# A change to a kernel

A Trainium2 kernel in raw Bass. Each change is traced through the code before it is run; then its result is given, and at the end why.

## The inputs

From the reference program:

~~~python
kernel_name = 'mk_metaformer_d1_conv_nchw384_r4_fc019b'
~~~

The reference program's inputs, by name, type and shape:

~~~text
x: float32 [1, 96, 48, 48]
L0_conv_w_qkv: float32 [288, 96]
L0_conv_b_qkv: float32 [288]
L0_conv_w_dw: float32 [288, 1, 3, 3]
L0_conv_b_dw: float32 [288]
L0_conv_w_proj: float32 [96, 96]
L0_conv_b_proj: float32 [96]
L0_conv_temperature: float32 [8, 1, 1]
L0_conv_a1: float32 [1]
L0_conv_a2: float32 [1]
L0_conv_a3: float32 [1]
L0_conv_a4: float32 [1]
L0_ffn_gate_w: float32 [96, 4]
L0_ffn_gate_b: float32 [4]
L0_ffn_w1: float32 [4, 96, 384]
L0_ffn_b1: float32 [4, 384]
L0_ffn_w2: float32 [4, 384, 96]
L0_ffn_b2: float32 [4, 96]
~~~

## The kernel

This version passes the check below. Parts that the changes do not touch are left out, as marked.

~~~python
import concourse.bass as bass
from concourse import mybir
from contextlib import ExitStack
F32 = mybir.dt.float32
F32R = mybir.dt.float32r
BF16 = mybir.dt.bfloat16
I32 = mybir.dt.int32
ALU = mybir.AluOpType
ACT = mybir.ActivationFunctionType
AX = mybir.AxisListType
C = 96
C1 = C + 1
IMG = 48
TOK = IMG * IMG
POOL = IMG // 2
PIX = POOL * POOL
PAD = POOL + 2
HEADS = 8
DH = C // HEADS
KEEP = (DH // 2, DH * 2 // 3, DH * 3 // 4, DH * 4 // 5)
CUTS = tuple(sorted(set(KEEP)))
NK = len(CUTS)
E = 4
HID = 4 * C
HT = HID // 128
NH = E * HT
BR = 5
BPX = BR * POOL
BLOCKS = (BPX,) * 4 + (PIX - 4 * BPX,)
NB = len(BLOCKS)
PH = 4
CH = PH * BPX
NT = NB * PH
NPAIR = NH // 2
LAG = 2
HB = 3
BANK = 512
HP = PIX // 2
TB = PIX // C
COLS = NB * CH
XW = C + E
P_QKV = 0
P_PROJ = P_QKV + 3 * C
P_PG = P_PROJ + C
P_PN = P_PG + E
P_GATE = P_PN + C1
P_DW = P_GATE + E
P_BDW = P_DW + 27
P_TEMP = P_BDW + 3
P_A = P_TEMP + 1
P_B2 = P_A + 4
P_END = P_B2 + E
K_ID = 0
K_BLK = K_ID + 128
K_THR = K_BLK + C
K_CEN = K_THR + DH * DH
K_GTHR = K_CEN + C
K_BG = K_GTHR + E * E
K_END = K_BG + E
S_RSQ = 0
S_NEG = S_RSQ + NT
S_EPS1 = S_NEG + NT
S_EPS2 = S_EPS1 + NT
S_GUARD = S_EPS2 + NT
S_END = S_GUARD + 1
LN1_GROUPS = (0, PH, 2 * PH, NT)
XT_PIECES = (0, 4, 8, 14, NT)
Q, K, V = 0, 1, 2
QKV_ORDER = ((Q, 0), (K, 0), (V, 0), (Q, 1), (K, 1), (V, 1), (Q, 2), (Q, 3), (K, 2), (Q, 4), (K, 3), (K, 4),
             (V, 2), (V, 3), (V, 4))
QKV_BANKS = (0, 1, 2, 6, 7)
QK_TURNS = {Q: (1, 2), K: (0, 5)}
XG_FIRST = 12
V_EARLY = 5
WHOLE = (0, 1, 2, 3)
KEPT = 4
R_MAGIC = 1596536000.0
R_C0 = 1.6056
R_K = 0.375 ** 0.5
IDLE_START = 18
def projected(g, c):
    return QKV_ORDER.index((g, c)) + 1
def owner(k):
    return ((0, 1, 2, 0) if k < 3 * PH else (1, 1, 2, 2))[k % PH]
def owner2(k):
    return (0, 1, 2, 0)[k % PH]
def owned(k, who, of):
    return sum(of(i) == who for i in range(k + 1))
def splits(n):
    return sum(i not in WHOLE for i in range(n + 1))
def finished(q):
    return tuple(e for e in range(E) if (HT * e + HT - 1) // 2 == q)
def build(nc, x, xt, par, b1, w1, w2, const, scratch, out):
    ctx = ExitStack()
    with ctx:
        def sb(name, shape, dt=F32):
            return ctx.enter_context(nc.sbuf_tensor(name, shape, dt))
        def sem(name):
            return ctx.enter_context(nc.semaphore(name))
        psum = ctx.enter_context(nc.psum_tensor("psum", [128, 8 * BANK], F32))
        def bank(b, rows=C, cols=BANK, at=0):
            return psum[0:rows, b * BANK + at:b * BANK + at + cols]
        xs = sb("xs", [C, COLS])
        pars = sb("pars", [C1, P_END])
        cst = sb("cst", [128, K_END])
        ident = cst[:, K_ID:K_ID + 128]
# ... lines 107 to 117 left out
        g1 = sb("g1", [C, E])
# ... lines 119 to 126 left out
        qkc = sb("qkc", [C, 2 * PIX])
        qkt = sb("qkt", [C, 2 * PIX])
        vc = sb("vc", [C, PIX])
        nbias = sb("nbias", [C, 1])
        warm = sb("warm", [C, 1])
        sqj = sb("sqj", [C, PIX])
        ssq = sb("ssq", [C, 3])
        rn = {n: sb("rn_" + n, [C, 2]) for n in ("v", "nv", "s", "t", "u", "y", "z", "w", "r")}
        rkc = sb("rkc", [C, 1])
        aw = sb("aw", [C, NK])
        rblk = sb("rblk", [C, C])
        sc_blk = sb("sc_blk", [C, C])
        sc = sb("sc", [C, DH])
        nmax = sb("nmax", [C, 1])
        ex = sb("ex", [C, DH])
        dif = sb("dif", [C, DH * DH])
# ... lines 143 to 152 left out
        gs = sb("gs", [BPX, NT * E])
        gm = sb("gm", [BPX, NT])
        gth = sb("gth", [BPX, NT * E])
# ... lines 156 to 162 left out
        gate_t = sb("gate_t", [NT * E, BPX])
        gb = sb("gb", [C, (NB - 1) * E * CH])
        hf = sb("hf", [128, HB * 2 * CH])
        h_hi = sb("h_hi", [128, HB * 2 * CH], F32R)
        h_lo = sb("h_lo", [128, HB * 2 * CH], F32R)
        y0 = pooled
        xt_in = [sem(f"xt_in{i}") for i in range(len(XT_PIECES) - 1)]
        x_in, par_in, ident_in, cst_in, w1_in, w2_in = (
            sem(n) for n in ("x_in", "par_in", "ident_in", "cst_in", "w1_in", "w2_in"))
# ... lines 172 to 174 left out
        g1_done, g1_copied, g2_done, g2_copied = (sem(n) for n in ("g1_done", "g1_copied", "g2_done", "g2_copied"))
# ... lines 176 to 179 left out
        turned, xn_ready = sem("turned"), sem("xn_ready")
        qkv_done, pool_done = sem("qkv_done"), sem("pool_done")
        vconv_done, v_half = sem("vconv_done"), sem("v_half")
        kconv_done, k_ready, q_first, q_tap, v_first, v_tap = (
            sem(n) for n in ("kconv_done", "k_ready", "q_first", "q_tap", "v_first", "v_tap"))
        aw_copied, aw_set = sem("aw_copied"), sem("aw_set")
        q_squared, k_squared, rk_done, spread_done = (
            sem(n) for n in ("q_squared", "k_squared", "rk_done", "spread_done"))
        qkt_done, qkt_copied, qt_copied, score_done = (
            sem(n) for n in ("qkt_done", "qkt_copied", "qt_copied", "score_done"))
        nmax_done, exp_done, att_ready, att_turned, att_copied = (
            sem(n) for n in ("nmax_done", "exp_done", "att_ready", "att_turned", "att_copied"))
        xg_done = sem("xg_done")
# ... lines 193 to 199 left out
        gs_done, tanh_done, gate_done, gate_turned, gate_copied, gate_out = (
            sem(n) for n in ("gs_done", "tanh_done", "gate_done", "gate_turned", "gate_copied", "gate_out"))
        gb_in = [sem(f"gb_in{c}") for c in range(NB)]
        l1_done, gelu_done, h_split, l2_done = (sem(n) for n in ("l1_done", "gelu_done", "h_split", "l2_done"))
        y0_done, kept_gated, y_gated = sem("y0_done"), sem("kept_gated"), sem("y_gated")
        acc = [sem(f"acc{c}") for c in range(NB)]
        out_done = sem("out_done")
        block = ctx.enter_context(nc.Block())
# ... lines 208 to 218 left out
        def half(ap, b, base=0):
            return ap[:, base + b * HP:base + (b + 1) * HP]
        def cols(ap, c, n=CH):
            return ap[:, c * n:(c + 1) * n]
        def phases(ap, c):
            return ap.rearrange("p (y n) -> p y n", y=PH)[:, :, 0:BLOCKS[c]]
        def block_of(ap, c):
            return phases(cols(ap, c), c)
        def out_of(b, c, rows=C):
            return phases(bank(b, rows, CH), c)
# ... lines 229 to 231 left out
        def pair_of(ap, n):
            return cols(ap, n % HB, 2 * CH).rearrange("p (j y n) -> p j y n", j=2, y=PH)[:, :, :, 0:BLOCKS[n // NPAIR]]
# ... lines 234 to 237 left out
        def turn_bank(c):
            return (3, 5)[c % 2]
# ... lines 240 to 248 left out
        def _(sp):
            for i, (a, b) in enumerate(zip(XT_PIECES, XT_PIECES[1:])):
                sp.dma_start(xte[:, a * C:b * C], xt[:, a * C:b * C]).then_inc(xt_in[i], 16)
            sp.dma_start(xs[:, :], x).then_inc(x_in, 16)
            sp.dma_start(w1s[0:C, :].rearrange("p (e h) -> p e h", e=E),
                         w1.rearrange("e d h -> d e h")).then_inc(w1_in, 16)
            sp.dma_start(w1s[C:C1, :], b1).then_inc(w1_in, 16)
            sp.dma_start(w2s[:, :].rearrange("p (j d) -> p j d", d=C),
                         w2.rearrange("e (t p) d -> p (e t) d", p=128)).then_inc(w2_in, 16)
            sp.wait_ge(gate_copied, 1)
            sp.dma_start(scratch, gate_t[:, :]).then_inc(gate_out, 16)
            sp.wait_ge(gate_out, 16)
            for c in range(NB):
                rows = scratch[c * PH * E:(c + 1) * PH * E, :].rearrange("a b -> (a b)")
                sp.dma_start(spread_gates(c), rows.unsqueeze(0).broadcast_to([C, E * CH])).then_inc(gb_in[c], 16)
            for c in range(NB):
                sp.wait_ge(acc[c], E + 1)
                sp.dma_start(out[:, c * CH:(c + 1) * CH], cols(xs, c)).then_inc(out_done, 16)
            sp.wait_ge(out_done, 16 * NB)
# ... lines 268 to 273 left out
            def normalise(k, src, done):
                pool.tensor_scalar(xnt[:, k * C:(k + 1) * C], src[:, k * C:(k + 1) * C], rs["r"][:, k:k + 1],
                                   rs["nmr"][:, k:k + 1], ALU.mult, ALU.add).then_inc(done[2], 1)
# ... lines 277 to 319 left out
        def _(act):
# ... lines 321 to 324 left out
            def normalise(k, src, done):
                act.activation(xnt[:, k * C:(k + 1) * C], src[:, k * C:(k + 1) * C], ACT.Identity,
                               scale=rs["r"][:, k:k + 1], bias=rs["nmr"][:, k:k + 1]).then_inc(done[1], 1)
            def take(c):
                act.wait_ge(turned, c + 1)
                act.activation(block_of(xn, c)[0:C], out_of(turn_bank(c), c), ACT.Copy).then_inc(xn_ready, 1)
# ... lines 331 to 333 left out
            act.wait_ge(ln1_rstd, 1)
            normalise(1, xte, normed)
            take(0)
            act.wait_ge(g1_done, 1)
            act.activation(g1[:, :], bank(4, cols=E, at=NT * E), ACT.Copy).then_inc(g1_copied, 1)
            act.wait_ge(ln1_rstd, 2)
            normalise(5, xte, normed)
            take(1)
            act.wait_ge(g2_done, 1)
            act.activation(pars[0:C1, P_PG:P_PG + E], bank(4, rows=C1, cols=E, at=NT * E), ACT.Copy).then_inc(
                g2_copied, 1)
            act.wait_ge(ln1_rstd, 3)
            normalise(9, xte, normed)
            normalise(12, xte, normed)
# ... lines 348 to 364 left out
            def turn_copy(g, b, at):
                act.wait_ge(qkt_done, at)
                act.activation(half(qkt, b, g * PIX), bank(QK_TURNS[g][b], cols=HP), ACT.Copy).then_inc(qkt_copied, 1)
# ... lines 368 to 388 left out
            act.wait_ge(k_squared, 1)
            act.activation(sqj[:, :], qkc[:, 0:PIX], ACT.Square, accum_out=ssq[:, 0:1]).then_inc(q_squared, 1)
            turn_copy(K, 0, 1)
            k_evict(1)
            act.wait_ge(q_squared, 1)
            k_square(1)
            turn_copy(Q, 1, 3)
            turn_copy(K, 1, 4)
            act.wait_ge(nmax_done, 1)
            act.activation(ex[:, :], sc[:, :], ACT.Exp, scale=rn["r"][:, 0:1], bias=nbias[:, 0:1]).then_inc(exp_done, 1)
            act.activation(warm[:, :], ssq[:, 0:1], ACT.Gelu)
            act.wait_ge(go_one, 1)
            def attended(b, i, j):
# ... lines 402 to 411 left out
            def take2(c):
                act.wait_ge(turned2, c + 1)
                act.activation(block_of(xn_hi, c)[0:C], out_of(turn_bank2(c), c), ACT.Copy).then_inc(xn2_hi, 1)
            def gelu(n):
                act.wait_ge(l1_done, n + 1)
                if n >= HB:
                    act.wait_ge(l2_done, 2 * (n - HB + 1))
                src = two_banks(n % 2 * 2, n // NPAIR)
                if n not in WHOLE:
                    act.activation(pair_of(h_hi, n), src, ACT.Gelu)
                act.activation(pair_of(hf, n), src, ACT.Gelu).then_inc(gelu_done, 1)
            def keep(e):
                act.wait_ge(l2_done, HT * (e + 1))
                act.activation(cols(y0, e), bank(4 + e % 2, cols=CH), ACT.Identity,
                               bias=pars[0:C, P_B2 + e:P_B2 + e + 1]).then_inc(y0_done, 1)
# ... lines 427 to 430 left out
            p_copy(1)
            gelu(0)
            gelu(1)
            act.wait_ge(ln2_rstd, 2)
            for k in range(PH, NT):
                if owner2(k) == 1:
                    normalise(k, x2t, normed2)
            gelu(2)
            take2(1)
            take2(2)
            act.wait_ge(gs_done, 1)
            act.activation(gth[:, :], gs[:, :], ACT.Tanh, scale=0.5).then_inc(tanh_done, 1)
            gelu(3)
            keep(0)
            gelu(4)
            keep(1)
            take2(3)
            act.wait_ge(gate_turned, 1)
            act.activation(gate_t[:, :], bank(7, NT * E, BPX), ACT.Copy).then_inc(gate_copied, 1)
            gelu(5)
            gelu(6)
            keep(2)
            take2(4)
            gelu(7)
            keep(3)
            for n in range(8, NB * NPAIR):
                gelu(n)
        @block.vector
        def _(dve):
            marks = [0]
            def mark(ins):
                marks[0] += 1
                ins.then_inc(dve_chain, 1)
                return marks[0]
            def need(n):
                dve.wait_ge(dve_chain, n)
            def rsqrt(b, z, rows, v, guard, op):
                at = {n: b[n][:, z] for n in b}
                n_cols = z.stop - z.start
                const = lambda of: steps[0:rows, of:of + n_cols]
# ... lines 471 to 491 left out
                n = mark(dve.scalar_tensor_tensor(at["w"], at["z"], 10 * R_K / 3, at["z"], ALU.add, ALU.mult))
                yield
                need(n)
                n = mark(dve.scalar_tensor_tensor(at["r"], at["w"], 5 * R_K * R_K, at["s"], ALU.add, ALU.mult))
                yield
                need(n)
            def moments(z, which):
                return mv[:, :].rearrange("p (t k) -> p t k", k=2)[:, z, which]
            def less_mean(z, done):
# ... lines 501 to 509 left out
            def normalise(k, src, done):
                dve.tensor_scalar(xnt[:, k * C:(k + 1) * C], src[:, k * C:(k + 1) * C], mv[:, 2 * k:2 * k + 1],
                                  rs["r"][:, k:k + 1], ALU.subtract, ALU.mult).then_inc(done[0], 1)
# ... lines 513 to 582 left out
                dve.scalar_tensor_tensor(o, tap(V, t, 1), w, o, ALU.mult, ALU.add).then_inc(v_tap, 1)
            for t in range(1, V_EARLY + 1):
                v_add_tap(t)
            dve.wait_ge(qkt_done, 2)
            dve.tensor_copy(half(qkt, 0), bank(QK_TURNS[Q][0], cols=HP)).then_inc(qt_copied, 1)
            dve.wait_ge(k_squared, 2)
            need(mark(dve.tensor_tensor(ssq[:, 1:2], ssq[:, 1:2], ssq[:, 2:3], ALU.add)))
            for _ in rsqrt(rn, slice(1, 2), C, ssq[:, 1:2], S_GUARD, ALU.max):
                pass
            dve.tensor_copy(rkc[:, :], rn["r"][:, 1:2]).then_inc(rk_done, 1)
            blk = cst[0:C, K_BLK:K_BLK + C]
            dve.wait_ge(cst_in, 16)
            dve.wait_ge(q_squared, 1)
            q_norm = rsqrt(rn, slice(0, 1), C, ssq[:, 0:1], S_GUARD, ALU.max)
            next(q_norm)
            dve.wait_ge(spread_done, 1)
            n = mark(dve.scalar_tensor_tensor(rblk[:, :], bank(6, cols=C), pars[0:C, P_TEMP:P_TEMP + 1], blk, ALU.mult,
                                              ALU.mult))
            next(q_norm)
            need(n)
            dve.wait_ge(score_done, 1)
            n = mark(dve.tensor_tensor(sc_blk[:, :], bank(3, cols=C), rblk[:, :], ALU.mult))
            next(q_norm)
            need(n)
            n = mark(dve.tensor_reduce(sc[:, :], sc_blk[:, :].rearrange("p (h d) -> p d h", d=DH), AX.X, ALU.add))
            next(q_norm)
            need(n)
            n_max = mark(dve.tensor_reduce(nmax[:, :], sc[:, :], AX.X, ALU.max, negate=True))
            sq3 = lambda t: t.rearrange("p (i j) -> p i j", j=DH)
            other = sc[:, :].unsqueeze(1).broadcast_to([C, DH, DH])
            own = sc[:, :].unsqueeze(2).broadcast_to([C, DH, DH])
            n = mark(dve.tensor_tensor(sq3(dif[:, :]), other, own, ALU.subtract))
            next(q_norm)
            next(q_norm)
            need(n)
            n = mark(dve.tensor_tensor(dif[:, :], dif[:, :], cst[0:C, K_THR:K_THR + DH * DH], ALU.is_gt))
            for _ in q_norm:
                pass
            need(n_max)
            dve.tensor_tensor(nbias[:, :], nmax[:, :], rn["r"][:, 0:1], ALU.mult).then_inc(nmax_done, 1)
            need(n)
            need(mark(dve.tensor_reduce(rank[:, :], sq3(dif[:, :]), AX.X, ALU.add)))
            dve.wait_ge(exp_done, 1)
            for i, cut in enumerate(CUTS):
# ... lines 627 to 643 left out
            def add_x(c):
                dve.wait_ge(x2p_done, 1 if c == 0 else 2)
                p = bank(7, BPX, C, at=c * XW).unsqueeze(1).broadcast_to([BPX, PH, C])
                dve.tensor_tensor(cols(x2t, c, PH * C).rearrange("p (y n) -> p y n", y=PH), p,
                                  cols(xte, c, PH * C).rearrange("p (y n) -> p y n", y=PH),
                                  ALU.add).then_inc(x2t_added, 1)
            def stats2(k):
                dve.wait_ge(x2t_added, k // PH + 1)
                dve.bn_stats(stats[:, k * 6:(k + 1) * 6], x2t[:, k * C:(k + 1) * C]).then_inc(ln2_stats, 1)
# ... lines 653 to 655 left out
            def low2(c):
                dve.wait_ge(xn2_hi, c + 1)
                dve.tensor_tensor(block_of(xn_lo, c)[0:C], out_of(turn_bank2(c), c),
                                  block_of(xn_hi, c)[0:C].bitcast(F32), ALU.subtract).then_inc(xn2_lo, 1)
# ... lines 660 to 672 left out
            stats2(4)
            stats2(5)
            low2(0)
            stats2(6)
            stats2(7)
            add_x(2)
            for k in range(8, 12):
                stats2(k)
            xg = bank(4, BPX, NT * E).rearrange("p (c y e) -> p c y e", c=NB, y=PH)
            pg = bank(7, BPX, NB * XW).rearrange("p (c n) -> p c n", c=NB)[:, :, C:XW].unsqueeze(2).broadcast_to(
                [BPX, NB, PH, E])
            dve.wait_ge(xg_done, 1)
            gs4 = gs[:, :].rearrange("p (c y e) -> p c y e", c=NB, y=PH)
            gs_sum = mark(dve.tensor_copy(gs4, xg))
            add_x(3)
            add_x(4)
            need(gs_sum)
            dve.tensor_tensor(gs4, pg, gs4, ALU.add).then_inc(gs_read, 1)
            for k in range(12, NT):
                stats2(k)
            for k in range(PH, NT):
                n = moments2(k)
# ... lines 695 to 715 left out
            n = mark(dve.tensor_tensor(by_pair, by_pair, thr, ALU.is_gt))
            need(n)
            n = mark(dve.tensor_reduce(grank[:, :], g4, AX.X, ALU.add))
            low2(1)
            low2(2)
            dve.wait_ge(tanh_done, 1)
            n = mark(dve.tensor_scalar(gden[:, :], gth[:, :], -1.0, 1.0, ALU.mult, ALU.add))
            mark(dve.tensor_scalar(gnum[:, :], gth[:, :], 1.0, None, ALU.add))
# ... lines 724 to 732 left out
            def add_residual(c):
                p = pr[:, c * BPX:c * BPX + BLOCKS[c]].unsqueeze(1).broadcast_to([C, PH, BLOCKS[c]])
                dve.tensor_tensor(block_of(xs, c), block_of(xs, c), p, ALU.add).then_inc(acc[c], 1)
            def split(n):
                if n in WHOLE:
                    return
                dve.wait_ge(gelu_done, n + 1)
                dve.tensor_tensor(pair_of(h_lo, n), pair_of(hf, n), pair_of(h_hi, n).bitcast(F32),
                                  ALU.subtract).then_inc(h_split, 1)
            def weigh(c, e):
                dve.wait_ge(gb_in[c], 16)
                g = c * E + e
                if g < KEPT:
# ... lines 746 to 757 left out
                    dve.wait_ge(y_gated, g - KEPT + 1)
                dve.wait_ge(acc[c], e + 1)
                dve.tensor_tensor(block_of(xs, c), block_of(xs, c), phases(slot(g), c), ALU.add).then_inc(acc[c], 1)
            dve.wait_ge(x_in, 16)
            dve.wait_ge(xg_done, 1)
            dve.wait_ge(proj_copied, 2)
            split(4)
            low2(3)
            add_residual(0)
            split(5)
            for c in range(1, NB):
                add_residual(c)
            last = NB * NPAIR - 1
            for n in range(NPAIR, last + 1):
                c, p = divmod(n, NPAIR)
                split(n)
                if n == 6:
                    low2(4)
                d, q = divmod(n - LAG, NPAIR)
                for e in finished(q) if d else ():
                    weigh(d, e)
# ... lines 779 to 789 left out
        def _(pe):
            def idle(n, b):
                for _ in range(n):
                    pe.matmul(bank(b, 128), idle_b[:, 0:128], idle_b[:, :], start=True, stop=True)
# ... lines 794 to 799 left out
            def turn(c):
                if c >= 2:
                    pe.wait_ge(xn_ready, c - 1)
                n = BLOCKS[c]
                for y in range(PH):
                    k = c * PH + y
                    pe.wait_ge(normed[owner(k)], owned(k, owner(k), owner))
                    ins = pe.transpose(bank(turn_bank(c), cols=n, at=y * BPX), xnt[0:n, k * C:(k + 1) * C],
                                       ident[0:n, 0:n])
                ins.then_inc(turned, 1)
            def x_scores(a, b):
                for k in range(a, b):
                    ins = pe.matmul(bank(4, BPX, E, at=k * E), xs[:, k * BPX:(k + 1) * BPX], g1[:, :], start=True,
                                    stop=True)
                return ins
# ... lines 815 to 826 left out
            def v_convolve(t):
                if t == 0:
                    pe.wait_ge(pool_done, projected(V, NB - 1))
                pe.wait_ge(diag_set, 9 + t + 1)
                ins = pe.matmul(bank(7, cols=HP), diag[:, (9 + t) * C:(10 + t) * C], tap(V, t, 0), start=(t == 0),
                                stop=(t == 8))
                if t == 8:
                    ins.then_inc(vconv_done, 1)
            def project_qkv(n):
                g, c = QKV_ORDER[n]
                pe.wait_ge(xn_ready, c + 1)
                if n >= 5:
                    pe.wait_ge(pool_done, n - 4)
                pe.matmul(out_of(QKV_BANKS[n % 5], c), pars[0:C1, P_QKV + g * C:P_QKV + (g + 1) * C], block_of(xn, c),
                          start=True, stop=True).then_inc(qkv_done, 1)
            pe.wait_ge(idle_set, 1)
            idle(IDLE_START, 3)
            pe.wait_ge(ident_in, 16)
            turn(0)
            idle(2, 0)
            pe.wait_ge(cst_in, 16)
            pe.wait_ge(par_in, 32)
            pe.matmul(bank(4, cols=E, at=NT * E), cst[0:C, K_CEN:K_CEN + C], pars[0:C, P_GATE:P_GATE + E], start=True,
                      stop=True).then_inc(g1_done, 1)
            pe.wait_ge(xn_left, 1)
            pe.wait_ge(xn_right, 1)
            for n in range(3):
                project_qkv(n)
            turn(1)
            pe.wait_ge(g1_copied, 1)
            pe.matmul(bank(4, rows=C1, cols=E, at=NT * E), pars[0:C, P_PN:P_PN + C1], g1[:, :], start=True,
                      stop=True).then_inc(g2_done, 1)
            for n in range(3, 6):
                project_qkv(n)
            pe.wait_ge(g2_copied, 1)
            pe.wait_ge(x_in, 16)
            x_scores(0, XG_FIRST)
            pe.wait_ge(xn_ready, 2)
            idle(2, 3)
            turn(2)
            idle(2, 5)
            turn(3)
            project_qkv(6)
            turn(4)
# ... lines 871 to 874 left out
            def turn_pixels(g, b):
                for t in range(TB // 2):
                    at = g * PIX + b * HP + t * C
                    ins = pe.transpose(bank(QK_TURNS[g][b], cols=C, at=t * C), qkc[:, at:at + C], ident[0:C, 0:C])
                ins.then_inc(qkt_done, 1)
            def scores(j):
                return pe.matmul(bank(3, cols=C), qkt[:, j * C:(j + 1) * C], qkt[:, PIX + j * C:PIX + (j + 1) * C],
                                 start=(j == 0), stop=(j == TB - 1))
# ... lines 883 to 886 left out
            pe.wait_ge(pool_done, projected(V, 2))
            turn_pixels(Q, 0)
            turn_pixels(Q, 1)
            pe.wait_ge(k_ready, 2)
            turn_pixels(K, 1)
            pe.wait_ge(qt_copied, 1)
            pe.wait_ge(qkt_copied, 1)
            for j in range(TB // 2):
                scores(j)
            pe.wait_ge(qkt_copied, 3)
            for j in range(TB // 2, TB):
                ins = scores(j)
            ins.then_inc(score_done, 1)
            v_convolve(0)
            pe.wait_ge(rk_done, 1)
            pe.wait_ge(pool_done, projected(V, 3))
            pe.matmul(bank(6, cols=C), rkc[:, :].broadcast_to([C, C]), ident[0:C, 0:C], start=True,
                      stop=True).then_inc(spread_done, 1)
            for t in range(1, 9):
                v_convolve(t)
            pe.wait_ge(att_ready, 1)
            pe.transpose(bank(3, cols=C, at=128), att_blk[:, :], ident[0:C, 0:C]).then_inc(att_turned, 1)
            idle(2, 2)
            pe.wait_ge(v_half, 1)
            pe.wait_ge(att_copied, 1)
            pe.matmul(bank(0, cols=HP), att_t[:, :], half(vc, 0), start=True, stop=True).then_inc(av_done, 1)
            idle(2, 2)
            def project(c):
                return pe.matmul(bank(7, BPX, XW, at=c * XW), go[:, c * BPX:(c + 1) * BPX], pars[:, P_PROJ:P_PROJ + XW],
                                 start=True, stop=True)
            def turn2(c):
                if c == 1:
                    pe.wait_ge(proj_copied, 2)
                if c == 2:
                    pe.wait_ge(gs_read, 1)
                if c >= 3:
                    pe.wait_ge(xn2_lo, c - 1)
                if c == 4:
                    pe.wait_ge(gate_copied, 1)
                n = BLOCKS[c]
                for y in range(PH):
                    k = c * PH + y
                    pe.wait_ge(normed2[owner2(k)], owned(k, owner2(k), owner2))
                    ins = pe.transpose(bank(turn_bank2(c), cols=n, at=y * BPX), xnt[0:n, k * C:(k + 1) * C],
                                       ident[0:n, 0:n])
                ins.then_inc(turned2, 1)
            pe.wait_ge(go_done, 1)
            project(0).then_inc(x2p_done, 1)
            x_scores(XG_FIRST, NT).then_inc(xg_done, 1)
            pe.wait_ge(v_tap, 8)
            pe.matmul(bank(1, cols=HP), att_t[:, :], half(vc, 1), start=True, stop=True).then_inc(av_done, 1)
            idle(3, 2)
            pe.wait_ge(go_done, 3)
            pe.wait_ge(att_copied, 1)
            pe.wait_ge(spread_done, 1)
# ... lines 942 to 945 left out
            for c in range(1, NB):
                ins = project(c)
            ins.then_inc(x2p_done, 1)
            idle(5, 2)
            turn2(0)
            idle(3, 2)
            def first(n):
                c, p = divmod(n, NPAIR)
                if n == 1:
                    pe.wait_ge(proj_copied, 1)
                if n >= 2:
                    pe.wait_ge(gelu_done, n - 1)
                if p == 0:
                    pe.wait_ge(xn2_hi, c + 1)
                for j in (2 * p, 2 * p + 1):
                    w = slice(j * 128, (j + 1) * 128)
                    ins = three(out_of(2 * (n % 2) + j % 2, c, 128), w1_hi[:, w], w1_lo[:, w], block_of(xn_hi, c),
                                block_of(xn_lo, c), low=(xn2_lo, c + 1) if j == 0 else None)
                ins.then_inc(l1_done, 1)
            def output_free(g):
                if g == 0:
                    pe.wait_ge(gs_read, 1)
                if g < 2:
                    return
                if g - 2 < KEPT:
                    pe.wait_ge(y0_done, g - 1)
                else:
                    pe.wait_ge(y_gated, g - 2 - KEPT + 1)
            def second(n):
                c, p = divmod(n, NPAIR)
                if n in WHOLE:
                    pe.wait_ge(gelu_done, n + 1)
                else:
                    pe.wait_ge(w_lo, 2 * E)
                    pe.wait_ge(h_split, splits(n))
                for j in (2 * p, 2 * p + 1):
                    e, t = divmod(j, HT)
                    if t == 0:
                        output_free(c * E + e)
                    o = out_of(4 + e % 2, c)
                    w = slice(j * C, (j + 1) * C)
                    if n in WHOLE:
                        ins = pe.matmul(o, w2s[:, w], pair_of(hf, n)[:, j % 2], start=(t == 0), stop=(t == HT - 1))
                    else:
                        ins = three(o, w2_hi[:, w], w2_lo[:, w], pair_of(h_hi, n)[:, j % 2], pair_of(h_lo, n)[:, j % 2],
                                    start=(t == 0), stop=(t == HT - 1))
                    ins.then_inc(l2_done, 1)
            pe.wait_ge(w_lo, E)
            pe.wait_ge(w2_in, 16)
            pe.wait_ge(hl_rows, 2)
            for n in range(NB * NPAIR):
                first(n)
                if n == 3:
                    turn2(1)
                    turn2(2)
                if n == 4:
                    turn2(3)
                if n == 5:
                    pe.wait_ge(gate_done, 1)
                    pe.wait_ge(xn2_lo, 3)
                    pe.transpose(bank(7, NT * E, BPX), gate[:, :], ident[0:BPX, 0:BPX]).then_inc(gate_turned, 1)
                if n == 6:
                    turn2(4)
                if n >= LAG:
                    second(n - LAG)
            for n in range(NB * NPAIR - LAG, NB * NPAIR):
                second(n)
def _constants(gate_b):
# ... lines 1014 to 1022 left out
def kernel(x, L0_conv_w_qkv, L0_conv_b_qkv, L0_conv_w_dw, L0_conv_b_dw, L0_conv_w_proj, L0_conv_b_proj,
# ... lines 1024 to 1058 left out
    args = [nc.dram_tensor(n, a.shape, mb.dt.float32, kind="ExternalInput").ap() for n, a in arrays.items()]
    scratch = nc.dram_tensor("gates", (NT * E, BPX), mb.dt.float32, kind="Internal").ap()
    out = nc.dram_tensor("out", (C, COLS), mb.dt.float32, kind="ExternalOutput").ap()
# ... lines 1062 to 1067 left out
~~~

## The check

Each version is built for the chip and then run in the instruction-level simulator with its race detector on. The run must end, and the outputs must be finite and agree with the reference within bounds. A version can fail by a data race, a semaphore race, a deadlock, NaN or inf, wrong values, a read of memory that it has not written, or a refusal by the build. The simulator fills memory that was never written with NaN and refuses most reads of bytes that still belong to an earlier tile.

## Change 1, to the kernel above

~~~diff
--- before.py
+++ after.py
@@ -62,28 +62,28 @@
 S_EPS1 = S_NEG + NT
 S_EPS2 = S_EPS1 + NT
 S_GUARD = S_EPS2 + NT
-S_END = S_GUARD + 1
+S_END = S_GUARD + 2
 LN1_GROUPS = (0, PH, 2 * PH, NT)
 XT_PIECES = (0, 4, 8, 14, NT)
 Q, K, V = 0, 1, 2
 QKV_ORDER = ((Q, 0), (K, 0), (V, 0), (Q, 1), (K, 1), (V, 1), (Q, 2), (Q, 3), (K, 2), (Q, 4), (K, 3), (K, 4),
              (V, 2), (V, 3), (V, 4))
 QKV_BANKS = (0, 1, 2, 6, 7)
-QK_TURNS = {Q: (1, 2), K: (0, 5)}
-XG_FIRST = 12
+QK_TURNS = {Q: (1, 2), K: (0, 0)}
+XG_CUTS = (0, 12, 15, 17, NT)
 V_EARLY = 5
 WHOLE = (0, 1, 2, 3)
 KEPT = 4
 R_MAGIC = 1596536000.0
 R_C0 = 1.6056
 R_K = 0.375 ** 0.5
-IDLE_START = 18
+IDLE_START = 16
 def projected(g, c):
     return QKV_ORDER.index((g, c)) + 1
 def owner(k):
     return ((0, 1, 2, 0) if k < 3 * PH else (1, 1, 2, 2))[k % PH]
 def owner2(k):
-    return (0, 1, 2, 0)[k % PH]
+    return ((0, 1, 2, 0) if k < 2 * PH else (1, 2, 1, 2) if k < 3 * PH else (0, 1, 2, 2))[k % PH]
 def owned(k, who, of):
     return sum(of(i) == who for i in range(k + 1))
 def splits(n):
@@ -127,12 +127,11 @@
         qkc = sb("qkc", [C, 2 * PIX])
         qkt = sb("qkt", [C, 2 * PIX])
         vc = sb("vc", [C, PIX])
-        nbias = sb("nbias", [C, 1])
+        rqt = sb("rqt", [C, 1])
         warm = sb("warm", [C, 1])
         sqj = sb("sqj", [C, PIX])
         ssq = sb("ssq", [C, 3])
         rn = {n: sb("rn_" + n, [C, 2]) for n in ("v", "nv", "s", "t", "u", "y", "z", "w", "r")}
-        rkc = sb("rkc", [C, 1])
         aw = sb("aw", [C, NK])
         rblk = sb("rblk", [C, C])
         sc_blk = sb("sc_blk", [C, C])
@@ -180,8 +179,8 @@
         turned, xn_ready = sem("turned"), sem("xn_ready")
         qkv_done, pool_done = sem("qkv_done"), sem("pool_done")
         vconv_done, v_half = sem("vconv_done"), sem("v_half")
-        kconv_done, k_ready, q_first, q_tap, v_first, v_tap = (
-            sem(n) for n in ("kconv_done", "k_ready", "q_first", "q_tap", "v_first", "v_tap"))
+        kconv_done, k_ready, k_late, q_first, q_tap, v_first, v_tap = (
+            sem(n) for n in ("kconv_done", "k_ready", "k_late", "q_first", "q_tap", "v_first", "v_tap"))
         aw_copied, aw_set = sem("aw_copied"), sem("aw_set")
         q_squared, k_squared, rk_done, spread_done = (
             sem(n) for n in ("q_squared", "k_squared", "rk_done", "spread_done"))
@@ -201,6 +200,7 @@
             sem(n) for n in ("gs_done", "tanh_done", "gate_done", "gate_turned", "gate_copied", "gate_out"))
         gb_in = [sem(f"gb_in{c}") for c in range(NB)]
         l1_done, gelu_done, h_split, l2_done = (sem(n) for n in ("l1_done", "gelu_done", "h_split", "l2_done"))
+        last_l1, last_gelu, last_split = sem("last_l1"), sem("last_gelu"), sem("last_split")
         y0_done, kept_gated, y_gated = sem("y0_done"), sem("kept_gated"), sem("y_gated")
         acc = [sem(f"acc{c}") for c in range(NB)]
         out_done = sem("out_done")
@@ -249,6 +249,7 @@
         def _(sp):
             for i, (a, b) in enumerate(zip(XT_PIECES, XT_PIECES[1:])):
                 sp.dma_start(xte[:, a * C:b * C], xt[:, a * C:b * C]).then_inc(xt_in[i], 16)
+            sp.wait_ge(xt_in[1], 16)
             sp.dma_start(xs[:, :], x).then_inc(x_in, 16)
             sp.dma_start(w1s[0:C, :].rearrange("p (e h) -> p e h", e=E),
                          w1.rearrange("e d h -> d e h")).then_inc(w1_in, 16)
@@ -334,14 +335,13 @@
             act.wait_ge(ln1_rstd, 1)
             normalise(1, xte, normed)
             take(0)
-            act.wait_ge(g1_done, 1)
-            act.activation(g1[:, :], bank(4, cols=E, at=NT * E), ACT.Copy).then_inc(g1_copied, 1)
             act.wait_ge(ln1_rstd, 2)
             normalise(5, xte, normed)
             take(1)
+            act.wait_ge(g1_done, 1)
+            act.activation(g1[:, :], bank(4, cols=E, at=NT * E), ACT.Copy).then_inc(g1_copied, 1)
             act.wait_ge(g2_done, 1)
-            act.activation(pars[0:C1, P_PG:P_PG + E], bank(4, rows=C1, cols=E, at=NT * E), ACT.Copy).then_inc(
-                g2_copied, 1)
+            act.activation(pars[0:C1, P_PG:P_PG + E], bank(5, rows=C1, cols=E), ACT.Copy).then_inc(g2_copied, 1)
             act.wait_ge(ln1_rstd, 3)
             normalise(9, xte, normed)
             normalise(12, xte, normed)
@@ -389,13 +389,14 @@
             act.wait_ge(k_squared, 1)
             act.activation(sqj[:, :], qkc[:, 0:PIX], ACT.Square, accum_out=ssq[:, 0:1]).then_inc(q_squared, 1)
             turn_copy(K, 0, 1)
-            k_evict(1)
             act.wait_ge(q_squared, 1)
-            k_square(1)
+            act.wait_ge(kconv_done, 2)
+            act.activation(half(sqj, 1), bank(5, cols=HP), ACT.Square, bias=conv_bias(K),
+                           accum_out=ssq[:, 2:3]).then_inc(k_squared, 1)
             turn_copy(Q, 1, 3)
             turn_copy(K, 1, 4)
             act.wait_ge(nmax_done, 1)
-            act.activation(ex[:, :], sc[:, :], ACT.Exp, scale=rn["r"][:, 0:1], bias=nbias[:, 0:1]).then_inc(exp_done, 1)
+            act.activation(ex[:, :], sc[:, :], ACT.Exp, bias=nmax[:, 0:1]).then_inc(exp_done, 1)
             act.activation(warm[:, :], ssq[:, 0:1], ACT.Gelu)
             act.wait_ge(go_one, 1)
             def attended(b, i, j):
@@ -420,6 +421,13 @@
                 if n not in WHOLE:
                     act.activation(pair_of(h_hi, n), src, ACT.Gelu)
                 act.activation(pair_of(hf, n), src, ACT.Gelu).then_inc(gelu_done, 1)
+            def last_gelus(n):
+                act.wait_ge(l2_done, 2 * (n - HB + 1))
+                for j in range(2):
+                    act.wait_ge(last_l1, j + 1)
+                    src = two_banks(n % 2 * 2, n // NPAIR)[:, j]
+                    act.activation(pair_of(h_hi, n)[:, j], src, ACT.Gelu)
+                    act.activation(pair_of(hf, n)[:, j], src, ACT.Gelu).then_inc(last_gelu, 1)
             def keep(e):
                 act.wait_ge(l2_done, HT * (e + 1))
                 act.activation(cols(y0, e), bank(4 + e % 2, cols=CH), ACT.Identity,
@@ -431,30 +439,35 @@
             p_copy(1)
             gelu(0)
             gelu(1)
+            gelu(2)
             act.wait_ge(ln2_rstd, 2)
             for k in range(PH, NT):
                 if owner2(k) == 1:
                     normalise(k, x2t, normed2)
-            gelu(2)
+            gelu(3)
+            keep(0)
+            act.wait_ge(gs_done, 1)
+            act.activation(gth[:, :], gs[:, :], ACT.Tanh, scale=0.5).then_inc(tanh_done, 1)
+            gelu(4)
+            keep(1)
             take2(1)
             take2(2)
-            act.wait_ge(gs_done, 1)
-            act.activation(gth[:, :], gs[:, :], ACT.Tanh, scale=0.5).then_inc(tanh_done, 1)
-            gelu(3)
-            keep(0)
-            gelu(4)
-            keep(1)
-            take2(3)
-            act.wait_ge(gate_turned, 1)
-            act.activation(gate_t[:, :], bank(7, NT * E, BPX), ACT.Copy).then_inc(gate_copied, 1)
             gelu(5)
             gelu(6)
             keep(2)
-            take2(4)
             gelu(7)
             keep(3)
-            for n in range(8, NB * NPAIR):
+            act.wait_ge(gate_turned, 1)
+            act.activation(gate_t[:, :], bank(7, NT * E, BPX), ACT.Copy).then_inc(gate_copied, 1)
+            gelu(8)
+            gelu(9)
+            take2(3)
+            gelu(10)
+            gelu(11)
+            take2(4)
+            for n in range(12, NB * NPAIR - 1):
                 gelu(n)
+            last_gelus(NB * NPAIR - 1)
         @block.vector
         def _(dve):
             marks = [0]
@@ -464,7 +477,7 @@
                 return marks[0]
             def need(n):
                 dve.wait_ge(dve_chain, n)
-            def rsqrt(b, z, rows, v, guard, op):
+            def rsqrt(b, z, rows, v, guard, op, done=None):
                 at = {n: b[n][:, z] for n in b}
                 n_cols = z.stop - z.start
                 const = lambda of: steps[0:rows, of:of + n_cols]
@@ -492,9 +505,15 @@
                 n = mark(dve.scalar_tensor_tensor(at["w"], at["z"], 10 * R_K / 3, at["z"], ALU.add, ALU.mult))
                 yield
                 need(n)
-                n = mark(dve.scalar_tensor_tensor(at["r"], at["w"], 5 * R_K * R_K, at["s"], ALU.add, ALU.mult))
-                yield
-                need(n)
+                last = dve.scalar_tensor_tensor(at["r"], at["w"], 5 * R_K * R_K, at["s"], ALU.add, ALU.mult)
+                if done:
+                    last.then_inc(done, 1)
+                    yield
+                    dve.wait_ge(done, 1)
+                else:
+                    n = mark(last)
+                    yield
+                    need(n)
             def moments(z, which):
                 return mv[:, :].rearrange("p (t k) -> p t k", k=2)[:, z, which]
             def less_mean(z, done):
@@ -583,44 +602,31 @@
                 dve.scalar_tensor_tensor(o, tap(V, t, 1), w, o, ALU.mult, ALU.add).then_inc(v_tap, 1)
             for t in range(1, V_EARLY + 1):
                 v_add_tap(t)
+            dve.wait_ge(kconv_done, 2)
+            dve.tensor_scalar(half(qkc, 1, PIX), bank(5, cols=HP), pars[0:C, P_BDW + K:P_BDW + K + 1], None,
+                              ALU.add).then_inc(k_late, 1)
             dve.wait_ge(qkt_done, 2)
             dve.tensor_copy(half(qkt, 0), bank(QK_TURNS[Q][0], cols=HP)).then_inc(qt_copied, 1)
             dve.wait_ge(k_squared, 2)
             need(mark(dve.tensor_tensor(ssq[:, 1:2], ssq[:, 1:2], ssq[:, 2:3], ALU.add)))
-            for _ in rsqrt(rn, slice(1, 2), C, ssq[:, 1:2], S_GUARD, ALU.max):
+            dve.wait_ge(q_squared, 1)
+            for _ in rsqrt(rn, slice(0, 2), C, ssq[:, 0:2], S_GUARD, ALU.max, rk_done):
                 pass
-            dve.tensor_copy(rkc[:, :], rn["r"][:, 1:2]).then_inc(rk_done, 1)
+            n = mark(dve.tensor_tensor(rqt[:, :], rn["r"][:, 0:1], pars[0:C, P_TEMP:P_TEMP + 1], ALU.mult))
             blk = cst[0:C, K_BLK:K_BLK + C]
             dve.wait_ge(cst_in, 16)
-            dve.wait_ge(q_squared, 1)
-            q_norm = rsqrt(rn, slice(0, 1), C, ssq[:, 0:1], S_GUARD, ALU.max)
-            next(q_norm)
+            need(n)
             dve.wait_ge(spread_done, 1)
-            n = mark(dve.scalar_tensor_tensor(rblk[:, :], bank(6, cols=C), pars[0:C, P_TEMP:P_TEMP + 1], blk, ALU.mult,
-                                              ALU.mult))
-            next(q_norm)
-            need(n)
+            need(mark(dve.scalar_tensor_tensor(rblk[:, :], bank(6, cols=C), rqt[:, 0:1], blk, ALU.mult, ALU.mult)))
             dve.wait_ge(score_done, 1)
-            n = mark(dve.tensor_tensor(sc_blk[:, :], bank(3, cols=C), rblk[:, :], ALU.mult))
-            next(q_norm)
-            need(n)
-            n = mark(dve.tensor_reduce(sc[:, :], sc_blk[:, :].rearrange("p (h d) -> p d h", d=DH), AX.X, ALU.add))
-            next(q_norm)
-            need(n)
-            n_max = mark(dve.tensor_reduce(nmax[:, :], sc[:, :], AX.X, ALU.max, negate=True))
+            need(mark(dve.tensor_tensor(sc_blk[:, :], bank(3, cols=C), rblk[:, :], ALU.mult)))
+            need(mark(dve.tensor_reduce(sc[:, :], sc_blk[:, :].rearrange("p (h d) -> p d h", d=DH), AX.X, ALU.add)))
+            dve.tensor_reduce(nmax[:, :], sc[:, :], AX.X, ALU.max, negate=True).then_inc(nmax_done, 1)
             sq3 = lambda t: t.rearrange("p (i j) -> p i j", j=DH)
             other = sc[:, :].unsqueeze(1).broadcast_to([C, DH, DH])
             own = sc[:, :].unsqueeze(2).broadcast_to([C, DH, DH])
-            n = mark(dve.tensor_tensor(sq3(dif[:, :]), other, own, ALU.subtract))
-            next(q_norm)
-            next(q_norm)
-            need(n)
-            n = mark(dve.tensor_tensor(dif[:, :], dif[:, :], cst[0:C, K_THR:K_THR + DH * DH], ALU.is_gt))
-            for _ in q_norm:
-                pass
-            need(n_max)
-            dve.tensor_tensor(nbias[:, :], nmax[:, :], rn["r"][:, 0:1], ALU.mult).then_inc(nmax_done, 1)
-            need(n)
+            need(mark(dve.tensor_tensor(sq3(dif[:, :]), other, own, ALU.subtract)))
+            need(mark(dve.tensor_tensor(dif[:, :], dif[:, :], cst[0:C, K_THR:K_THR + DH * DH], ALU.is_gt)))
             need(mark(dve.tensor_reduce(rank[:, :], sq3(dif[:, :]), AX.X, ALU.add)))
             dve.wait_ge(exp_done, 1)
             for i, cut in enumerate(CUTS):
@@ -673,22 +679,18 @@
             stats2(4)
             stats2(5)
             low2(0)
-            stats2(6)
-            stats2(7)
-            add_x(2)
-            for k in range(8, 12):
-                stats2(k)
             xg = bank(4, BPX, NT * E).rearrange("p (c y e) -> p c y e", c=NB, y=PH)
             pg = bank(7, BPX, NB * XW).rearrange("p (c n) -> p c n", c=NB)[:, :, C:XW].unsqueeze(2).broadcast_to(
                 [BPX, NB, PH, E])
             dve.wait_ge(xg_done, 1)
             gs4 = gs[:, :].rearrange("p (c y e) -> p c y e", c=NB, y=PH)
             gs_sum = mark(dve.tensor_copy(gs4, xg))
+            add_x(2)
             add_x(3)
             add_x(4)
             need(gs_sum)
             dve.tensor_tensor(gs4, pg, gs4, ALU.add).then_inc(gs_read, 1)
-            for k in range(12, NT):
+            for k in range(6, NT):
                 stats2(k)
             for k in range(PH, NT):
                 n = moments2(k)
@@ -716,8 +718,6 @@
             n = mark(dve.tensor_tensor(by_pair, by_pair, thr, ALU.is_gt))
             need(n)
             n = mark(dve.tensor_reduce(grank[:, :], g4, AX.X, ALU.add))
-            low2(1)
-            low2(2)
             dve.wait_ge(tanh_done, 1)
             n = mark(dve.tensor_scalar(gden[:, :], gth[:, :], -1.0, 1.0, ALU.mult, ALU.add))
             mark(dve.tensor_scalar(gnum[:, :], gth[:, :], 1.0, None, ALU.add))
@@ -739,6 +739,11 @@
                 dve.wait_ge(gelu_done, n + 1)
                 dve.tensor_tensor(pair_of(h_lo, n), pair_of(hf, n), pair_of(h_hi, n).bitcast(F32),
                                   ALU.subtract).then_inc(h_split, 1)
+            def last_splits(n):
+                for j in range(2):
+                    dve.wait_ge(last_gelu, j + 1)
+                    dve.tensor_tensor(pair_of(h_lo, n)[:, j], pair_of(hf, n)[:, j],
+                                      pair_of(h_hi, n)[:, j].bitcast(F32), ALU.subtract).then_inc(last_split, 1)
             def weigh(c, e):
                 dve.wait_ge(gb_in[c], 16)
                 g = c * E + e
@@ -758,20 +763,30 @@
                     dve.wait_ge(y_gated, g - KEPT + 1)
                 dve.wait_ge(acc[c], e + 1)
                 dve.tensor_tensor(block_of(xs, c), block_of(xs, c), phases(slot(g), c), ALU.add).then_inc(acc[c], 1)
+            split(4)
+            low2(1)
+            split(5)
+            low2(2)
             dve.wait_ge(x_in, 16)
             dve.wait_ge(xg_done, 1)
             dve.wait_ge(proj_copied, 2)
-            split(4)
-            low2(3)
-            add_residual(0)
-            split(5)
-            for c in range(1, NB):
+            for c in range(2):
                 add_residual(c)
             last = NB * NPAIR - 1
             for n in range(NPAIR, last + 1):
                 c, p = divmod(n, NPAIR)
-                split(n)
+                if n == last:
+                    last_splits(n)
+                else:
+                    split(n)
                 if n == 6:
+                    add_residual(2)
+                    add_residual(3)
+                if n == 7:
+                    add_residual(4)
+                if n == 9:
+                    low2(3)
+                if n == 11:
                     low2(4)
                 d, q = divmod(n - LAG, NPAIR)
                 for e in finished(q) if d else ():
@@ -807,8 +822,8 @@
                     ins = pe.transpose(bank(turn_bank(c), cols=n, at=y * BPX), xnt[0:n, k * C:(k + 1) * C],
                                        ident[0:n, 0:n])
                 ins.then_inc(turned, 1)
-            def x_scores(a, b):
-                for k in range(a, b):
+            def x_scores(i):
+                for k in range(XG_CUTS[i], XG_CUTS[i + 1]):
                     ins = pe.matmul(bank(4, BPX, E, at=k * E), xs[:, k * BPX:(k + 1) * BPX], g1[:, :], start=True,
                                     stop=True)
                 return ins
@@ -844,27 +859,26 @@
             pe.wait_ge(ident_in, 16)
             turn(0)
             idle(2, 0)
-            pe.wait_ge(cst_in, 16)
             pe.wait_ge(par_in, 32)
-            pe.matmul(bank(4, cols=E, at=NT * E), cst[0:C, K_CEN:K_CEN + C], pars[0:C, P_GATE:P_GATE + E], start=True,
-                      stop=True).then_inc(g1_done, 1)
             pe.wait_ge(xn_left, 1)
             pe.wait_ge(xn_right, 1)
             for n in range(3):
                 project_qkv(n)
             turn(1)
-            pe.wait_ge(g1_copied, 1)
-            pe.matmul(bank(4, rows=C1, cols=E, at=NT * E), pars[0:C, P_PN:P_PN + C1], g1[:, :], start=True,
-                      stop=True).then_inc(g2_done, 1)
+            pe.wait_ge(cst_in, 16)
+            pe.matmul(bank(4, cols=E, at=NT * E), cst[0:C, K_CEN:K_CEN + C], pars[0:C, P_GATE:P_GATE + E], start=True,
+                      stop=True).then_inc(g1_done, 1)
             for n in range(3, 6):
                 project_qkv(n)
-            pe.wait_ge(g2_copied, 1)
+            pe.wait_ge(g1_copied, 1)
+            pe.matmul(bank(5, rows=C1, cols=E), pars[0:C, P_PN:P_PN + C1], g1[:, :], start=True,
+                      stop=True).then_inc(g2_done, 1)
+            idle(2, 3)
             pe.wait_ge(x_in, 16)
-            x_scores(0, XG_FIRST)
-            pe.wait_ge(xn_ready, 2)
+            x_scores(0)
             idle(2, 3)
             turn(2)
-            idle(2, 5)
+            pe.wait_ge(g2_copied, 1)
             turn(3)
             project_qkv(6)
             turn(4)
@@ -887,30 +901,29 @@
             pe.wait_ge(pool_done, projected(V, 2))
             turn_pixels(Q, 0)
             turn_pixels(Q, 1)
-            pe.wait_ge(k_ready, 2)
+            pe.wait_ge(k_late, 1)
+            pe.wait_ge(qkt_copied, 1)
             turn_pixels(K, 1)
             pe.wait_ge(qt_copied, 1)
-            pe.wait_ge(qkt_copied, 1)
             for j in range(TB // 2):
                 scores(j)
             pe.wait_ge(qkt_copied, 3)
             for j in range(TB // 2, TB):
                 ins = scores(j)
             ins.then_inc(score_done, 1)
-            v_convolve(0)
             pe.wait_ge(rk_done, 1)
             pe.wait_ge(pool_done, projected(V, 3))
-            pe.matmul(bank(6, cols=C), rkc[:, :].broadcast_to([C, C]), ident[0:C, 0:C], start=True,
+            pe.matmul(bank(6, cols=C), rn["r"][:, 1:2].broadcast_to([C, C]), ident[0:C, 0:C], start=True,
                       stop=True).then_inc(spread_done, 1)
-            for t in range(1, 9):
+            for t in range(9):
                 v_convolve(t)
             pe.wait_ge(att_ready, 1)
             pe.transpose(bank(3, cols=C, at=128), att_blk[:, :], ident[0:C, 0:C]).then_inc(att_turned, 1)
-            idle(2, 2)
+            x_scores(1)
             pe.wait_ge(v_half, 1)
             pe.wait_ge(att_copied, 1)
             pe.matmul(bank(0, cols=HP), att_t[:, :], half(vc, 0), start=True, stop=True).then_inc(av_done, 1)
-            idle(2, 2)
+            x_scores(2)
             def project(c):
                 return pe.matmul(bank(7, BPX, XW, at=c * XW), go[:, c * BPX:(c + 1) * BPX], pars[:, P_PROJ:P_PROJ + XW],
                                  start=True, stop=True)
@@ -932,10 +945,10 @@
                 ins.then_inc(turned2, 1)
             pe.wait_ge(go_done, 1)
             project(0).then_inc(x2p_done, 1)
-            x_scores(XG_FIRST, NT).then_inc(xg_done, 1)
             pe.wait_ge(v_tap, 8)
             pe.matmul(bank(1, cols=HP), att_t[:, :], half(vc, 1), start=True, stop=True).then_inc(av_done, 1)
-            idle(3, 2)
+            x_scores(3).then_inc(xg_done, 1)
+            idle(2, 2)
             pe.wait_ge(go_done, 3)
             pe.wait_ge(att_copied, 1)
             pe.wait_ge(spread_done, 1)
@@ -946,7 +959,7 @@
             for c in range(1, NB):
                 ins = project(c)
             ins.then_inc(x2p_done, 1)
-            idle(5, 2)
+            idle(2, 2)
             turn2(0)
             idle(3, 2)
             def first(n):
@@ -961,7 +974,10 @@
                     w = slice(j * 128, (j + 1) * 128)
                     ins = three(out_of(2 * (n % 2) + j % 2, c, 128), w1_hi[:, w], w1_lo[:, w], block_of(xn_hi, c),
                                 block_of(xn_lo, c), low=(xn2_lo, c + 1) if j == 0 else None)
-                ins.then_inc(l1_done, 1)
+                    if n == NB * NPAIR - 1:
+                        ins.then_inc(last_l1, 1)
+                if n < NB * NPAIR - 1:
+                    ins.then_inc(l1_done, 1)
             def output_free(g):
                 if g == 0:
                     pe.wait_ge(gs_read, 1)
@@ -975,11 +991,13 @@
                 c, p = divmod(n, NPAIR)
                 if n in WHOLE:
                     pe.wait_ge(gelu_done, n + 1)
-                else:
+                elif n < NB * NPAIR - 1:
                     pe.wait_ge(w_lo, 2 * E)
                     pe.wait_ge(h_split, splits(n))
                 for j in (2 * p, 2 * p + 1):
                     e, t = divmod(j, HT)
+                    if n == NB * NPAIR - 1:
+                        pe.wait_ge(last_split, j - 2 * p + 1)
                     if t == 0:
                         output_free(c * E + e)
                     o = out_of(4 + e % 2, c)
@@ -995,19 +1013,19 @@
             pe.wait_ge(hl_rows, 2)
             for n in range(NB * NPAIR):
                 first(n)
-                if n == 3:
+                if n >= LAG:
+                    second(n - LAG)
+                if n == 4:
                     turn2(1)
                     turn2(2)
-                if n == 4:
-                    turn2(3)
-                if n == 5:
+                if n == 7:
                     pe.wait_ge(gate_done, 1)
                     pe.wait_ge(xn2_lo, 3)
                     pe.transpose(bank(7, NT * E, BPX), gate[:, :], ident[0:BPX, 0:BPX]).then_inc(gate_turned, 1)
-                if n == 6:
+                if n == 9:
+                    turn2(3)
+                if n == 11:
                     turn2(4)
-                if n >= LAG:
-                    second(n - LAG)
             for n in range(NB * NPAIR - LAG, NB * NPAIR):
                 second(n)
 def _constants(gate_b):
~~~

### Trace

1. Hunks in order.
- Constants: `S_END` grows by one column, K turns become banks (0, 0), `XG_CUTS` replaces `XG_FIRST`, `IDLE_START` becomes 16, `owner2` is redrawn.
- Buffers: `nbias` and `rkc` go, `rqt` [96,1] comes. Semaphores `k_late`, `last_l1`, `last_gelu`, `last_split` are new.
- SP: `x` waits for `xt_in[1]`.
- ACT: the g1 copy follows `take(1)`; g2 is read from bank 5; `k_evict(1)` and `k_square(1)` become a Square of bank 5; Exp uses `nmax`; gelu, keep and take2 are reordered; `last_gelus` is added.
- DVE: `rsqrt` gets `done`; an eviction of bank 5 increments `k_late`; one two-column rsqrt is used; scores carry q's norm; stats2, add_x, low2 and residuals move; `last_splits` is added.
- PE: g1, g2, x_scores, spread, turn2 and gate-turn move; the last pair signals per half.

2. Does g2 in bank 5 meet `take(1)`? `turn_bank(1)` is 5. PE issues g2 after `project_qkv(3)`, which waits `xn_ready` 2, so `take(1)` has completed. The next writer, `turn(3)`, comes after `pe.wait_ge(g2_copied, 1)`. `turn(2)` uses bank 3 and needs only `xn_ready` 1. The removed `xn_ready` 2 wait is already met by projection 3.

3. Can g1/g2 deadlock? ACT reaches `g1_done` after `take(1)`; PE issues `turn(1)` and then g1. ACT then waits for g2, which now follows `project_qkv(5)` and its `pool_done` 1. A pool_block(0) placed on ACT behind `normalise(12)` would close a cycle, but its lines are left out. Nothing printed on ACT increments `pool_done`. Open, with no printed fault.

4. Bank 4: g1 sits in columns 80..83 and `x_scores(0)` in 0..47. PE waits `g1_copied` before g2, hence before x_scores. XG_CUTS gives k 0-11, 12-14, 15-16 and 17-19, in all 20 = NT. `xg_done` sits on the last piece; DVE waits for it before `tensor_copy(gs4, xg)`. `start=True` clears bits only, so earlier columns keep their data.

5. K's half turns share bank 0. K0 raises `qkt_done` to 1 and ACT copies it (`qkt_copied` 1); PE now waits for that before `turn_pixels(K, 1)`. ACT then copies Q1 at 3 and K1 at 4, bringing `qkt_copied` to 3, and the second scores wait for 3. The later av matmul into bank 0 follows those waits.

6. Who writes qkc's second K half? DVE writes `half(qkc, 1, PIX)`, columns 864..1151, after `kconv_done` 2, and PE waits `k_late` 1. The tensor_scalar takes fp32 PSUM to SBUF with a [C,1] scalar, which is legal. k_convolve is left out, so bank 5 as its output rests on these reads. The next writer of bank 5 is `turn2(0)`. ACT's read of it raises `k_squared` to 2, DVE waits for that before `rk_done`, and PE waits `rk_done`. This is ordered.

7. Do ACT and DVE collide on bank 5? Both wait only `kconv_done` 2, and nothing printed orders the Square read against the DVE read. The Trainium skill's PSUM page counts read against read on one bank and quadrant as a collision on silicon. As a memory race, two reads change nothing. Whether the simulator's detector reports such a pair is not shown. This stays a real doubt.

8. Accumulators: Q's Square writes all of sqj, and ACT waits `q_squared` before rewriting half 1. `ssq[:,2:3]` is added into column 1 after `k_squared` 2, with `need`. DVE waits `q_squared` before rsqrt on columns 0:2. The final op increments `rk_done`; DVE waits for it before `rqt`, and PE before its broadcast of `rn["r"][:, 1:2]`.

9. Is the guard written for two columns? `const` reads steps at S_GUARD and S_GUARD+1. The fill of `steps` is in left-out lines. If it covers up to S_END, the new column is set; no printed line says otherwise.

10. Mathematics: before, sc lacked q's norm and Exp used `scale=r`, bias `nmax*r`. Now rblk = spread * (rq * temp) * blk, so sc holds it already and exp(sc + nmax) is the same. Ranking is by sign of difference under a positive scale, up to the unseen thresholds. `nmax_done` rides on the max, and sc was waited for before it.

11. owner2: ACT owns 5, 8, 10, 13, 17 after block 0; its loop ascends and filters by owner2. PE for k=8 wants `owned` = 3 from ACT (1, 5, 8), for k=10 it wants 4. The loops on Pool and DVE are left out. stats2(6) onward wait on `x2t_added`, and add_x(2..4) precede them.

12. First trips of the expert pipeline: second(0) gives `l2_done` 2, which gelu(3) needs (2). second(1) gives 4, enough for keep(0) (3) and gelu(4) (4). At n=4 second(2) gives 6, enough for keep(1). turn2(1) and turn2(2) follow, then take2(1), take2(2), and gelu(5). first(6) needs `xn2_hi` 2 and `xn2_lo` 2; DVE runs split(4), with gelu 4 already done, and then low2(1). No cycle.

13. Middle trips: at n=6 second(4) needs `h_split` 1 and `y0_done` 2, both met. At n=7 second(5) gives 12 for keep(3); the gate turn wants `xn2_lo` 3 from low2(2), which follows split(5). ACT copies the gate after keep(3). At n=9 turn2(3) follows second(7), ACT takes it after gelu(9), and DVE's low2(3) follows split(9). weigh(1,0) follows and, its body being partly left out, supplies the `y_gated` 1 that second(9) needs at n=11. turn2(4) then has `gate_copied`, and low2(4) follows split(11).

14. Last trip, n=29: `gelu_done` reaches 29, first(29) needs 28. Slot 29 % 3 = 2 was last used by n=26; ACT waits `l2_done` 54 = 2*27. Halves use banks 2 and 3, each signalled by `last_l1`. While ACT reads bank 2, PE writes bank 3, so there is no collision. `last_split` 1 and 2 gate j=10 and 11. second(28) needs h_split 25, the splits of n=4..28.

15. Residuals: c=0,1 precede the loop, c=2,3 come at n=6, c=4 at n=7; every weigh for those blocks comes at n≥15. Expert adds wait `acc[c]`, and the output waits E+1 as before.

16. Weighing: every printed wait has a supplier placed ahead of it. The riskiest access is DVE's bank 5 eviction beside ACT's Square: writers are closed off by `k_late` and `rk_done`, but the two reads have no order. The unseen guard fill and pool_block come second. No certain fault stands, so a pass is the likelier forecast, with a bank conflict as the main alternative.

Verdict before the run: it passes the check (chance of passing: 68 in 100).

### Result

The version failed with a data race.

~~~text
PsumBankConflict: PSUM bank conflict (core 0): Activation READ(psum) and the earlier DVE READ(psum) both use PSUM bank 5, partitions 0-31, and nothing orders them: the earlier instruction is DVE instruction #115 and engine Activation is only synchronized with DVE instructions through #109.
Prior Instruction I-565 : DVE TensorScalarPtr wait:S[kconv_done]>=2 out=[dt.float32@qkc_set+864:[[1152, 96], [1, 288]]] in=[dt.float32@psum_set+2560:[[4096, 96], [1, 288]], dt.float32@pars_set+517:[[528, 96], [1, 1]]] op0=AluOpType.add reverse0=False op1=AluOpType.bypass reverse1=False apply_transpose=False is_tensor_scalar_addr=False is_scalar_tensor_tensor=False is_tensor_tensor_scan=False negate_second_output=False  update:S[k_late]++1
Current Instruction I-198 : ACT Activation wait:S[kconv_done]>=2 out=[dt.float32@sqj_set+288:[[576, 96], [1, 288]], dt.float32@ssq_set+2:[[3, 96], [1, 1]]] in=[dt.float32@psum_set+2560:[[4096, 96], [1, 288]], dt.float32@pars_set+517:[[528, 96], [1, 1]], 1, 0] func=ActivationFunctionType.Square  update:S[k_squared]++1
~~~

## Trying a fix

Step 7 found this fault: I-565, DVE's eviction with `k_late`, and I-198, ACT's Square with `k_squared`, both read bank 5 after only `kconv_done` 2. ACT's Square needs `k_late` 1; DVE already waits for `k_squared` 2 only after its eviction.

~~~diff
--- before.py
+++ after.py
@@ -392,4 +392,5 @@
             act.wait_ge(q_squared, 1)
             act.wait_ge(kconv_done, 2)
+            act.wait_ge(k_late, 1)
             act.activation(half(sqj, 1), bank(5, cols=HP), ACT.Square, bias=conv_bias(K),
                            accum_out=ssq[:, 2:3]).then_inc(k_squared, 1)
~~~

The wait puts DVE's completed read before ACT's read. `k_late` reaches 1 once, and the printed DVE work before it needs no later ACT result; PE needs only `qkt_copied` 1, already supplied, so no printed cycle appears. The left-out early V taps should behave likewise. A guard fill that misses the second column, or another conflict later in the reordered pipeline, could still surface; a pass is likelier. Chance of passing: 82 in 100.

The patched version passed the check.

The run confirms that `act.wait_ge(k_late, 1)` orders the two reads, and that the new step hides no further fault that this check finds; the patched version was not run on a chip. It cures the fault and keeps the whole change; the Square, and the ACT work behind it, now start only after DVE's eviction has completed. Moving DVE's `k_squared` 2 wait above its eviction would give the opposite order. That the left-out V taps cause no cycle was a guess, and the pass bears it out.

## Why change 1 failed

The deciding rule is in the Trainium skill's PSUM page: ScalarE and VectorE must be ordered per bank and quadrant, reads against reads included. In the passing kernel `k_evict(1)` and `k_square(1)` both stood in ACT's stream; their bodies are left out, so that no second engine read the K convolution's output in bank 5 there is likely. On a chip the same page measured overlapping reads as `PSUM_COLLISION`, mostly with wrong data.

The trace in hindsight. Step 7 kept the exact pair only as "a real doubt" and discounted it with "two reads change nothing". The PSUM rule that it cites one sentence earlier should have decided the case. It also left the detector open; the result shows that the check reports an unordered pair of reads by ScalarE and VectorE on one PSUM bank and quadrant as a data race. Step 16 repeated "the two reads have no order" yet wrote "No certain fault stands".

Step 6 is sound for the writer of bank 5 that it names, but its "This is ordered" does not reach the other reader.

The pipeline counts recheck: `l2_done` 54 for n=29, 25 splits through n=28, and x_scores pieces of 12, 3, 2 and 3, in all 20. The patch leaves the guard column and `pool_block` as they were, and the patched version passed, so neither was a fault for the simulator.

To carry over. When a change moves one of two PSUM reads to another engine, look for a semaphore between the two readers, not only between writer and reader. Two reads of one bank and quadrant by ScalarE and VectorE need an order just as a write and a read do.
